# A change to a kernel

A Trainium2 kernel in raw Bass for eight cores. Each change is traced through the code before it is run; then its result is given, and at the end why.

## The inputs

From the reference program:

~~~python
kernel_name = 'mk_seq_preln_d1_jaxref_1024_7ed302'
def setup_inputs(seed: int = 0):
    np.random.seed(seed)
    _w = jnp.asarray
    def _L0_attn_setup():
        import jax, jax.numpy as jnp
        import numpy as np
        H = 16
        LN_EPS = 1e-05
        def _layernorm(x, g, b):
            mu = jnp.mean(x, axis=-1, keepdims=True)
            var = jnp.mean(jnp.square(x - mu), axis=-1, keepdims=True)
            return (x - mu) * jax.lax.rsqrt(var + LN_EPS) * g + b
        key = jax.random.key(seed)
        ks = jax.random.split(key, 4)
        B, T, D = (32, 1024, 1024)
        s = 1.0 / np.sqrt(D)
        return {'x': jax.random.normal(ks[0], (B, T, D), dtype=jnp.float32), 'ln_g': jnp.ones((D,), jnp.float32), 'ln_b': jnp.zeros((D,), jnp.float32), 'Wq': jax.random.normal(ks[1], (D, D), dtype=jnp.float32) * s, 'bq': jnp.zeros((D,), jnp.float32), 'Wk': jax.random.normal(ks[2], (D, D), dtype=jnp.float32) * s, 'bk': jnp.zeros((D,), jnp.float32), 'Wv': jax.random.normal(ks[3], (D, D), dtype=jnp.float32) * s, 'bv': jnp.zeros((D,), jnp.float32)}
    _L0_attn_in = _L0_attn_setup()
    def _L0_ffn_setup():
        import jax, jax.numpy as jnp
        import numpy as np
        DIM = 1024
        HIDDEN = 3072
        SCALE = 1.0 / 127.0
        def _dequant(w_int, dtype):
            return w_int.astype(dtype) * jnp.asarray(SCALE, dtype)
        key = jax.random.key(seed)
        k_x, k_g, k_u, k_d = jax.random.split(key, 4)
        x = jax.random.normal(k_x, (4, 2048, DIM), dtype=jnp.float32)
        w_gate = jax.random.randint(k_g, (HIDDEN, DIM), -127, 128, dtype=jnp.int32)
        w_up = jax.random.randint(k_u, (HIDDEN, DIM), -127, 128, dtype=jnp.int32)
        w_down = jax.random.randint(k_d, (DIM, HIDDEN), -127, 128, dtype=jnp.int32)
        return {'x': x, 'w_gate': w_gate, 'w_up': w_up, 'w_down': w_down}
    _L0_ffn_in = _L0_ffn_setup()
    _d = {
        "L0_attn_x": _L0_attn_in["x"],
        "L0_attn_ln_g": _L0_attn_in["ln_g"],
        "L0_attn_ln_b": _L0_attn_in["ln_b"],
        "L0_attn_Wq": _L0_attn_in["Wq"],
        "L0_attn_bq": _L0_attn_in["bq"],
        "L0_attn_Wk": _L0_attn_in["Wk"],
        "L0_attn_bk": _L0_attn_in["bk"],
        "L0_attn_Wv": _L0_attn_in["Wv"],
        "L0_attn_bv": _L0_attn_in["bv"],
        "L0_ffn_w_gate": _L0_ffn_in["w_gate"],
        "L0_ffn_w_up": _L0_ffn_in["w_up"],
        "L0_ffn_w_down": _L0_ffn_in["w_down"],
    }
    _x0 = _d["L0_attn_x"]
    _d["L0_attn_x"] = jax.random.normal(jax.random.fold_in(jax.random.key(seed), 1), (16, 2048, 1024), dtype=_x0.dtype)
    del _x0
    return _d
~~~

## The kernel

This version passes the check below. Parts that the changes do not touch are left out, as marked.

~~~python
import numpy as np
import concourse.bass as bass
import concourse.mybir as mybir
from concourse.bass_utils import run_bass_kernel_spmd
F32 = mybir.dt.float32
BF16 = mybir.dt.bfloat16
I32 = mybir.dt.int32
AF = mybir.ActivationFunctionType
AX = mybir.AxisListType
OP = mybir.AluOpType
NCORES = 8
T = 2048
D = 1024
HID = 3072
NSEQ = 2
TOK = NSEQ * T
NCH = TOK // 128
CPS = T // 128
# ... lines 19 to 27 stand in the diff
    def __init__(self, nc):
        self.nc = nc
        self.queue = {e: [] for e in self.ENGINES}
        self.count = {}
        self.handle = {}
        for name in self.SIGNAL.values():
            self._sem(name)
# ... lines 35 to 43 left out
    def op(self, eng, fn, *after, signal=True):
        if not signal:
            self.queue[eng].append((_flat(after), fn, None, 0))
            return None
        h, tok = self._bump(self.SIGNAL[eng], 1)
        self.queue[eng].append((_flat(after), fn, h, 1))
        return tok
    def dma(self, eng, sem, out, in_, *after):
        h, tok = self._bump("d_" + sem, 16)
        self.queue[eng].append((_flat(after), lambda e: e.dma_start(out=out, in_=in_), h, 16))
        return tok
# ... lines 55 to 72 left out
def _flat(tokens):
    out = []
    for t in tokens:
        if t is None:
# ... lines 77 to 79 left out
        else:
            out.append(t)
    return out
class Slots:
    def __init__(self, n):
        self.n = n
        self.free = [[] for _ in range(n)]
def build():
    nc = bass.Bass("TRN2", target_bir_lowering=False)
    def din(name, shape, dt=F32):
        return nc.dram_tensor(name, shape, dt, kind="ExternalInput").ap()
    def scratch(name, shape, dt):
        return nc.dram_tensor(name, shape, dt, kind="Internal").ap()
    x_in = din("x", [TOK, D])
    g_in = din("ln_g", [128, NDT])
    b_in = din("ln_b", [128, NDT])
    w_in = {w: din("W" + w, [NDT, 128, D]) for w in "qkv"}
# ... lines 97 to 110 stand in the diff
    s_m = scratch("s_m", [NSEQ, D], F32)
    arena = nc.alloc_sbuf_tensor("arena", [128, 207 * KB], mybir.dt.uint8)
    base = nc.lookup_mloc(arena).addr
    def A(name, shape, dt, kb):
        return nc.alloc_sbuf_tensor_at(name, shape, dt, offset=base + int(kb * KB)).ap()
    ident = A("ident_f", [128, 128], F32, 0)
    ones = A("ones", [128, 128], F32, 0.5)
    identb = A("ident_b", [128, 128], BF16, 1)
    st = A("st", [128, NCH, 12], F32, 1.25)
    st3 = A("st3", [128, NCH, 6], F32, 2.75)
# ... lines 121 to 126 left out
    bst = A("bst", [128, 2, 12], F32, 4)
    rq = A("rq", [128, 2, 16], F32, 4.25)
    mrow = A("mrow", [NDT, NSEQ, 128], F32, 4.5)
    att = A("att", [128, NSEQ, NDT, 130], F32, 8)
# ... lines 131 to 145 stand in the diff
    xt = A("xt", [128, 8, 2, NDT, 128], BF16, 128.5)
    x1 = A("x1", [128, 2, D], F32, 160.5)
    wkst = A("wkst", [128, NDT, D], F32, 84.5)
    t1 = A("t1", [128, D], F32, 168.5)
    hl1 = A("hl1", [128, 2, D], BF16, 172.5)
    bk_bc = A("bk_bc", [128, D], F32, 176.5)
    bv_bc = A("bv_bc", [128, D], F32, 180.5)
# ... lines 153 to 174 stand in the diff
    pfree = [[] for _ in range(8)]
    turn = [0]
    def next_bank():
        i = turn[0] % 4
        turn[0] += 1
        return i
    def mm(out, lhsT, rhs, start, stop, *after, signal=False):
        return P.op("tensor", lambda e: e.matmul(out, lhsT, rhs, start=start, stop=stop,
                                                 skip_group_check=True), *after, signal=signal)
    def group(pairs, *after, bank=None):
        i = next_bank() if bank is None else bank
        tok = None
        for n, (lhsT, rhs) in enumerate(pairs):
            last = n == len(pairs) - 1
            tok = mm(pb[i], lhsT, rhs, n == 0, last, *((list(after) + pfree[i]) if n == 0 else ()),
                     signal=last)
        return i, tok
    def dve(fn, *after):
        return P.op("vector", fn, *after)
    def act(fn, *after):
        return P.op("scalar", fn, *after)
    def pool(fn, *after):
        return P.op("gpsimd", fn, *after)
    xs = Slots(4)
    xtok = {}
    def load_x(c, i):
        xtok[c] = P.dma("sync", f"x{i}", xbuf(i), x_in[c * 128:(c + 1) * 128, :], xs.free[i])
    load_x(0, 0)
    c_id = P.dma("gpsimd", "c0", ident, ident_in[:, :])
# ... lines 204 to 208 left out
    def moments(src, dst, i, *after):
        a = dve(lambda e: e.bn_stats(out=bst[:, i, 0:6], in_=src[:, 0:512]), *after, bfree[i])
        b = dve(lambda e: e.bn_stats(out=bst[:, i, 6:12], in_=src[:, 512:1024]))
        g = dve(lambda e: e.bn_aggr(out=dst[:, 0:2],
                                    in_=bst[:, i, :].rearrange("p (g x) -> p g x", x=6)), a, b)
        bfree[i] = [g]
        return g
# ... lines 216 to 229 left out
    tfree = [[], []]
    hlfree = [[], []]
    def normal(src, scale, shift, j, *after):
        t, hl = tbuf[j], hlbuf[j]
        a = act(lambda e: e.activation(out=t, in_=src, func=AF.Identity, bias=shift, scale=scale),
                *after, tfree[j])
        b = dve(lambda e: e.tensor_copy(out=hl[:, 0], in_=t), a, hlfree[j])
        d = dve(lambda e: e.tensor_sub(out=hl[:, 1], in0=t, in1=hl[:, 0]), b)
        tfree[j] = [d]
        return a, d
    def turned(j, ready, dst, *after):
        hl = hlbuf[j]
        out = []
        for v in range(2):
            for k in range(NDT):
                tok = P.op("tensor", lambda e, v=v, k=k: e.transpose(
                    pbb[v][:, k * 128:(k + 1) * 128], hl[:, v, k * 128:(k + 1) * 128], identb),
                    *((ready, c_idb, pfree[6 + v]) if k == 0 else ()), signal=k == NDT - 1)
            flat = dst[:, v].rearrange("p a b -> p (a b)")
            if v == 0:
                m = act(lambda e, flat=flat, v=v: e.copy(flat, pbb[v]), tok, *after)
            else:
                m = dve(lambda e, flat=flat, v=v: e.tensor_copy(out=flat, in_=pbb[v]), tok, *after)
            pfree[6 + v] = [m]
            out.append(m)
        hlfree[j] = [tok]
        return out
# ... lines 257 to 260 left out
    def weight_pair(w, slot, k, buf, ld):
        hi = act(lambda e: e.activation(out=wsl[slot][:, 0, k, :], in_=buf, func=AF.Copy,
                                        scale=g_col[:, k:k + 1]), ld, c_g, wfree[slot])
        lo = dve(lambda e: e.scalar_tensor_tensor(out=wsl[slot][:, 1, k, :], in0=buf,
# ... lines 265 to 276 left out
    def weight_tile(w, slot, k):
        i = nst[0] % 2
        nst[0] += 1
        buf = stage[:, i, :]
# ... lines 281 to 283 left out
        stg.free[i] = [wtok[w][-1]]
    wsum = {}
    wtok = {w: [] for w in "qkv"}
    def bias_row(w, dst, src, banks=(None, None)):
        nonlocal accfree
        ld = P.dma("sync", "brow" + w, dst, src.partition_broadcast(128))
        out = []
        for h in range(2):
            hs = slice(h * 512, (h + 1) * 512)
            i, tok = group([(ones, acc[:, hs])], c_ones, wsum[w], bank=banks[h])
            m = dve(lambda e, i=i, hs=hs: e.tensor_add(out=dst[:, hs], in0=dst[:, hs], in1=pb[i]),
                    tok, ld)
            pfree[i] = [m]
            out.append(m)
        accfree = [tok]
        return out
    def bias_col(w):
        nonlocal accfree
        ld = P.dma("sync", "bqc", bq_in_col, bq_in[:, :])
        i = next_bank()
        for k in range(NDT):
            tok = mm(pb[i][:, k:k + 1], acc[:, k * 128:(k + 1) * 128], ones[:, 0:1], True, True,
                     *((wsum[w], pfree[i]) if k == 0 else ()), signal=k == NDT - 1)
        m = dve(lambda e: e.tensor_add(out=bq_col, in0=bq_in_col, in1=pb[i][:, 0:NDT]), tok, ld)
        pfree[i] = [m]
        accfree = [tok]
        return m
    def project(w, slot, tile, h, *after, bank=None):
        hs = slice(h * 512, (h + 1) * 512)
        pairs = []
        for k in range(NDT):
# ... lines 315 to 327 stand in the diff
    xstore = {}
    xready = {}
    kfree = [[], []]
    kstore = {}
# ... lines 332 to 335 left out
    def prep_a(c):
        sready[c] = stats(c, c % 4)
    def prep_b(c):
        s = st[:, c, :]
        a, nready[c] = normal(xbuf(c % 4), s[:, 7:8], s[:, 9:10], c % 2, sready[c][0])
        xs.free[c % 4] = [a]
    def prep_c(c):
        i = c % 8
        xready[c] = turned(c % 2, nready[c], xt[:, i], xts.free[i])
        xstore[c] = P.dma("gpsimd", f"xst{i}", s_xT[c],
                          xt[:, i].rearrange("p v a b -> p (v a b)"), xready[c])
    def max_done(s):
        out = []
        for h in range(2):
            i = next_bank()
            for j in range(4):
                k = 4 * h + j
                tok = P.op("tensor", lambda e, i=i, j=j, k=k: e.transpose(
                    pb[i][:, j * 128:(j + 1) * 128], kmax[:, s, k * 128:(k + 1) * 128], ident),
                    *((kmtok[s], c_id, pfree[i]) if j == 0 else ()), signal=j == 3)
            m = dve(lambda e, i=i, h=h: e.tensor_reduce(
                out=mcol[:, s, 4 * h:4 * h + 4], in_=pb[i].rearrange("p (a b) -> p a b", b=128),
                axis=AX.X, op=OP.max), tok)
# ... lines 359 to 364 left out
        pfree[i] = [m]
# ... lines 366 to 378 left out
    first = [next_bank(), next_bank()]
    for k in range(NDT):
# ... lines 381 to 385 left out
        for h in range(2):
            for n, (a, b) in enumerate(((0, 0), (0, 1), (1, 0))):
                tok = mm(pb[first[h]], xt[:, 0, a, k, :], wsl[0][:, b, k, h * 512:(h + 1) * 512],
                         k == 0 and n == 0, k == NDT - 1 and n == 2,
                         *((wtok["k"][k], xready[0]) if n == 0 else ()),
                         signal=k == NDT - 1 and n == 2)
# ... lines 392 to 408 left out
    klast = None
    for c in range(NCH):
# ... lines 411 to 416 left out
        ev = []
        for h in range(2):
            hs = slice(h * 512, (h + 1) * 512)
            pi, tok = early[c][h] if c in early else project("k", 0, xt[:, i], h, xready[c])
# ... lines 421 to 426 left out
        xts.free[i] = [tok, xstore[c]]
        klast = tok
# ... lines 429 to 444 left out
    kls = Slots(3)
    for i in range(3):
        kls.free[i] = []
    klk = {}
# ... lines 449 to 452 left out
    ekready = {}
    vready = {}
    attready = {}
    def load_k(c):
        i = c % 3
        klk[c] = P.dma("sync", f"kl{i}", kl[:, i, :], s_k[c * 128:(c + 1) * 128, :], kstore[c], kls.free[i])
# ... lines 459 to 468 left out
        kls.free[i] = [b]
# ... lines 470 to 473 left out
        ekready[c] = (b, estok)
    def attend(c):
        s, j = c // CPS, c % 2
        b0 = 4 + 2 * s
        for p in range(NDT):
            tok = mm(pb[b0 + p // 4][:, (p % 4) * 128:(p % 4 + 1) * 128],
# ... lines 480 to 482 left out
                     signal=p == NDT - 1)
# ... lines 484 to 488 left out
    def sums_done(s):
        nonlocal esfree
        i = next_bank()
        for p in range(NDT):
            tok = mm(pb[i][:, p:p + 1], esum[:, p * 128:(p + 1) * 128], ones[:, 0:1], True, True,
                     *((estok, c_ones, pfree[i]) if p == 0 else ()), signal=p == NDT - 1)
        esfree = [tok]
        r = dve(lambda e: e.reciprocal(out=rk[:, s, :], in_=pb[i][:, 0:NDT]), tok)
        pfree[i] = [r]
        rkready[s] = r
    def attend_done(s, last):
# ... lines 500 to 502 left out
        for n in range(2):
            for q in range(2):
                ps = slice(64 * q, 64 * q + 64)
                m = dve(lambda e, n=n, q=q, ps=ps: e.tensor_tensor(
                    out=att[ps, s, 4 * n:4 * n + 4, 64 * q:64 * q + 64],
                    in0=pb[b0 + n][ps, :].rearrange("p (a b) -> p a b", b=128)[:, :, 64 * q:64 * q + 64],
                    in1=rk[ps, s, 4 * n:4 * n + 4].unsqueeze(2).to_broadcast([64, 4, 64]),
                    op=OP.mult), r, last, c_att)
                out.append(m)
            pfree[b0 + n] = [out[-2], out[-1]]
        attready[s] = out
    for c in range(4):
        load_xt(32 + c, c)
# ... lines 516 to 521 stand in the diff
        if c + 4 < NCH:
            load_xt(32 + c + 4, c + 4)
        if c + 2 < NCH:
            load_k(c + 2)
        ev = []
        for h in range(2):
            hs = slice(h * 512, (h + 1) * 512)
            pi, tok = project("v", 1, xt[:, i], h, xready[c])
            m = dve(lambda e, pi=pi, hs=hs, c=c: e.tensor_add(
                out=vs[:, c % 2, hs], in0=pb[pi], in1=bv_bc[:, hs]), tok, c_bv, vfree[c % 2])
            pfree[pi] = [m]
            ev.append(m)
            if h == 0 and c > 0:
                attend(c - 1)
            if h == 0 and (c + 1) % CPS == 0:
                sums_done(c // CPS)
            if h == 0 and c + 1 < NCH:
                exps(c + 1)
        vready[c] = ev
        xts.free[i] = [tok]
        if 1 <= c <= NDT:
# ... lines 543 to 590 stand in the diff
        src = pb[b][:, 0:130 * m_].rearrange("p (a b) -> p a b", b=130)
        a = dve(lambda e: e.reciprocal(out=r.rearrange("p (a b) -> p a b", b=2), in_=src[:, :, 128:130]), tok)
        m = dve(lambda e: e.tensor_tensor(
            out=yt[:, 384 * n:384 * n + 128 * m_].rearrange("p (a l) -> p a l", l=64),
            in0=src[:, :, 0:128].rearrange("p a (h l) -> p a h l", l=64),
            in1=r.rearrange("p (a b) -> p a b", b=2).unsqueeze(3).to_broadcast([128, m_, 2, 64]),
            op=OP.mult), a, ytfree)
        pfree[b] = [m]
# ... lines 599 to 651 stand in the diff
            pairs = []
            for d in range(NDT):
                for a, v in ((0, 0), (0, 1), (1, 0)):
                    pairs.append((wsl[0][:, a, d, es], xt[:, s0:s0 + 4, v, d, :]))
            pi, tok = group(pairs, wtok["q"][-1], [xready[4 * b + j] for j in range(4)])
            i = nq % 3
            nq += 1
            m = act(lambda e, pi=pi, i=i, k=k: e.activation(out=qs[:, i, :], in_=pb[pi], func=AF.Exp,
                                                            bias=bq_col[:, k:k + 1]), tok, c_bq, qfree[i])
# ... lines 661 to 758 stand in the diff
    return nc
_NC_CACHE = {}
def kernel(**inputs):
    def arr(name, dt=np.float32):
        return np.asarray(inputs[name], dtype=dt)
    x = np.ascontiguousarray(arr("L0_attn_x"))
    B = x.shape[0]
    per = B // NCORES
    if "main" not in _NC_CACHE:
        _NC_CACHE["main"] = build()
    nc = _NC_CACHE["main"]
    def cols(v):
# ... lines 771 to 779 stand in the diff
        "Wq": wt("L0_attn_Wq"),
        "Wk": wt("L0_attn_Wk"),
        "Wv": wt("L0_attn_Wv"),
# ... lines 783 to 790 stand in the diff
    for c in range(NCORES):
        m = dict(common)
        m["x"] = np.ascontiguousarray(x[c * per:(c + 1) * per].reshape(per * x.shape[1], x.shape[2]))
        in_maps.append(m)
    res = run_bass_kernel_spmd(nc, in_maps, core_ids=list(range(NCORES)))
    out = np.concatenate([np.asarray(r["out"]) for r in res.results], axis=0)
    return out.reshape(B, x.shape[1], x.shape[2])
~~~

## The check

Each version is built for the chip and then run in the instruction-level simulator with its race detector on. The run must end, and the outputs must be finite and agree with the reference within bounds. A version can fail by a data race, a semaphore race, a deadlock, NaN or inf, wrong values, a read of memory that it has not written, or a refusal by the build. The simulator fills memory that was never written with NaN and refuses most reads of bytes that still belong to an earlier tile.

## Change 1, to the kernel above

~~~diff
--- before.py
+++ after.py
@@ -19,9 +19,22 @@
 NDT = D // 128
 NHC = HID // 128
 NBLK = TOK // 512
+NPAIR = NHC // 2
+NSB = TOK // 1024
 EPS = 1e-5
 QS = 1.0 / 127.0
 KB = 1024
+SEQ = (3, 2, 1, 5, 4, 7, 6)
+BANK = {3: "P", 2: "Q", 1: "R", 5: "P", 4: "Q", 7: "R", 6: "T"}
+ASUM = {1: (11, 22, OP.add), 2: (21, 22, OP.add), 5: (11, 12, OP.add),
+        6: (21, 11, OP.subtract), 7: (12, 22, OP.subtract)}
+BSUM = {1: (11, 22, OP.add), 3: (12, 22, OP.subtract), 4: (21, 11, OP.subtract),
+        6: (11, 12, OP.add), 7: (21, 22, OP.add)}
+APLAIN = {3: 11, 4: 22}
+BPLAIN = {2: 11, 5: 22}
+APLACE = {1: 0, 2: 1, 5: 2, 6: 3, 7: 4, 3: 5, 4: 6}
+BPLACE = {1: 0, 3: 1, 4: 2, 6: 3, 7: 4, 2: 5, 5: 6}
+WBLOCK = {11: 5, 22: 6, 12: 7, 21: 8}
 class Prog:
     ENGINES = ("sync", "gpsimd", "vector", "scalar", "tensor")
     SIGNAL = {"tensor": "te", "vector": "dv", "scalar": "ac", "gpsimd": "po"}
@@ -97,14 +110,15 @@
     bq_in = din("bq", [128, NDT])
     bk_in = din("bk", [D])
     bv_in = din("bv", [D])
-    wgu_in = din("wgu", [NHC, 128, 2 * D], I32)
-    wd_in = din("wd", [128, NHC * D], I32)
+    wgu_in = din("wgu", [NPAIR, 2, 128, 4 * 512], I32)
+    wd_in = din("wd", [NPAIR, 128, 4 * 512], I32)
     ident_in = din("ident", [128, 128])
     out_hbm = nc.dram_tensor("out", [TOK, D], F32, kind="ExternalOutput").ap()
-    s_wgu = scratch("s_wgu", [NHC, 128, 2 * D], BF16)
-    s_wd = scratch("s_wd", [128, NHC * D], BF16)
+    s_wgu = scratch("s_wgu", [NPAIR, 2, 128, 7 * 512], BF16)
+    s_wd = scratch("s_wd", [7, 128, NPAIR, 512], BF16)
     s_xT = scratch("s_xT", [NCH, 128, 2 * D], BF16)
-    s_hT = scratch("s_hT", [NCH, 128, 2 * D], BF16)
+    s_n = scratch("s_n", [NSB, 7, 4, 128, D], BF16)
+    s_g = scratch("s_g", [NCH // 2, 7, 128, NPAIR, 256], BF16)
     s_k = scratch("s_k", [TOK, D], F32)
     s_qT = scratch("s_qT", [NDT, 128, TOK], F32)
     s_h = scratch("s_h", [TOK, D], F32)
@@ -131,15 +145,19 @@
     x0 = A("x0", [128, 2, D], F32, 16.5)
     t0 = A("t0", [128, D], F32, 24.5)
     hl0 = A("hl0", [128, 2, D], BF16, 28.5)
-    ht = A("ht", [128, 2, NDT, 128], BF16, 32.5)
-    qc = A("qc", [128, 2, NDT, 128], F32, 36.5)
-    rb = A("rb", [128, D], F32, 44.5)
-    yt = A("yt", [128, D], F32, 48.5)
     kst = A("kst", [128, 2, D], F32, 32.5)
     kmax = A("kmax", [128, NSEQ, D], F32, 40.5)
     ek = A("ek", [128, 2, D], F32, 32.5)
     vs = A("vs", [128, 2, D], F32, 40.5)
     esum = A("esum", [128, D], F32, 48.5)
+    qc = A("qc", [128, 2, NDT, 128], F32, 24.5)
+    rb = A("rb", [128, D], F32, 32.5)
+    yt = A("yt", [128, D], F32, 36.5)
+    ty = A("ty", [128, D], F32, 40.5)
+    nb = A("nb", [128, 4, 512], F32, 44.5)
+    nsum = A("nsum", [128, 2, 512], F32, 116.5)
+    npr = A("npr", [128, 2, 2, 512], BF16, 120.5)
+    wb = [A(f"wb{i}", [128, 9, 512], BF16, kb) for i, kb in enumerate((160.5, 169.5, 16.5))]
     wsl = [A(f"w{i}", [128, 2, NDT, D], BF16, 52.5 + 32 * i) for i in range(2)]
     stage = A("stage", [128, 2, D], F32, 116.5)
     acc = A("acc", [128, D], F32, 124.5)
@@ -153,22 +171,21 @@
     m_bc = A("m_bc", [128, NSEQ, D], F32, 184.5)
     kl = A("kl", [128, 3, D], F32, 192.5)
     qs = A("qs", [128, 3, 512], F32, 192.5)
-    wd_a = A("wd_a", [128, 16, D], BF16, 52.5)
-    ring = A("ring", [128, 6, 2, NDT, 128], BF16, 84.5)
-    ost = A("ost", [128, 2, 512], F32, 108.5)
-    h1 = A("h1", [128, 2, D], F32, 112.5)
-    h_b = A("h_b", [128, 4, 2, 512], BF16, 120.5)
-    h_a = A("h_a", [128, 16, 2, 512], BF16, 128.5)
-    hx = A("hx", [128, 4, 2, NDT, 128], BF16, 160.5)
-    wd_b = A("wd_b", [128, 8, D], BF16, 176.5)
-    h_c = A("h_c", [128, 4, 2, 512], BF16, 192.5)
-    gt = A("gt", [128, 3, 512], F32, 200.5)
+    nx = [A(f"nx{i}", [128, 4, 2, 4, 128], BF16, 160.5 + 8 * i if i < 4 else 84.5 + 8 * (i - 4))
+          for i in range(7)]
+    ring = [A(f"ring{i}", [128, 7, 4, 128], BF16, kb) for i, kb in enumerate((108.5, 198.5, 52.5, 59.5))]
+    hf = A("hf", [128, 9, 512], F32, 66.5)
+    ho = A("ho", [128, 7, 4, 2, 128], BF16, 128.5)
+    ps = A("ps", [128, 2, 3, 512], F32, 142.5)
+    gt = [A(f"gt{i}", [128, 512], F32, kb) for i, kb in enumerate((124.5, 126.5, 154.5, 156.5))]
+    wdn = [A(f"wdn{i}", [128, NPAIR, 512], BF16, kb)
+           for i, kb in enumerate((16.5, 28.5, 40.5, 160.5, 172.5, 84.5, 96.5))]
+    hring = [A(f"hr{i}", [128, NPAIR, 2, 128], BF16, kb)
+             for i, kb in enumerate((108.5, 198.5, 116.5, 52.5, 58.5, 64.5, 70.5))]
+    h1 = [A(f"h1{i}", [128, 2, D], F32, kb) for i, kb in enumerate((184.5, 76.5))]
+    ost = A("ost", [128, 4, 512], F32, 128.5)
     def xbuf(i):
         return x0[:, i, :] if i < 2 else x1[:, i - 2, :]
-    def hid(hc):
-        return h_a[:, hc] if hc < 16 else (h_b[:, hc - 16] if hc < 20 else h_c[:, hc - 20])
-    def wdown(hc):
-        return wd_a[:, hc] if hc < 16 else wd_b[:, hc - 16]
     pb = [nc.alloc_psum_tensor(f"pb{i}", [128, 512], F32).ap() for i in range(8)]
     pbb = [pb[6 + v].bitcast(BF16) for v in range(2)]
     P = Prog(nc)
@@ -315,13 +332,33 @@
             for a, b in ((0, 0), (0, 1), (1, 0)):
                 pairs.append((tile[:, a, k, :], wsl[slot][:, b, k, hs]))
         return group(pairs, wtok[w][-1], *after, bank=bank)
-    cast = []
-    def cast_piece(n):
-        if n < NHC:
-            cast.append(P.dma("gpsimd", "cast", s_wgu[n], wgu_in[n]))
-        elif n < NHC + 12:
-            s = slice((n - NHC) * 2 * D, (n - NHC + 1) * 2 * D)
-            cast.append(P.dma("gpsimd", "cast", s_wd[:, s], wd_in[:, s]))
+    wbs = Slots(3)
+    wbl = {}
+    wbsum = {}
+    wgu_st = {}
+    wd_st = {}
+    NPIECE = 3 * NPAIR
+    def piece_load(n):
+        i = n % 3
+        src = wgu_in[n // 2, n % 2] if n < 2 * NPAIR else wd_in[n - 2 * NPAIR]
+        wbl[n] = P.dma("gpsimd", f"wb{i}", wb[i][:, 5:9, :].rearrange("p a b -> p (a b)"), src, wbs.free[i])
+    def piece_sum(n):
+        buf = wb[n % 3]
+        sums, place = (ASUM, APLACE) if n < 2 * NPAIR else (BSUM, BPLACE)
+        wbsum[n] = [dve(lambda e, m=m, a=a, b=b, op=op: e.tensor_tensor(
+            out=buf[:, place[m], :], in0=buf[:, WBLOCK[a], :], in1=buf[:, WBLOCK[b], :], op=op),
+            wbl[n], wbs.free[n % 3]) for m, (a, b, op) in sums.items()]
+    def piece_store(n):
+        i = n % 3
+        if n < 2 * NPAIR:
+            t = P.dma("sync", f"wbs{i}", s_wgu[n // 2, n % 2], wb[i][:, 0:7, :].rearrange("p a b -> p (a b)"),
+                      wbsum[n])
+            wgu_st[n] = t
+        else:
+            t = P.dma("sync", f"wbs{i}", s_wd[:, :, n - 2 * NPAIR, :].transpose([1, 0, 2]), wb[i][:, 0:7, :],
+                      wbsum[n])
+            wd_st[n - 2 * NPAIR] = t
+        wbs.free[i] = [t]
     sready = {}
     nready = {}
     xts = Slots(8)
@@ -516,6 +553,10 @@
     for c in range(2):
         load_k(c)
     exps(0)
+    kend = [klast, kfree[0], kfree[1], tfree, hlfree, ev, xs.free]
+    for i in range(3):
+        wbs.free[i] = kend
+    piece_load(0)
     c_bq = None
     for c in range(NCH):
         i = c % 8
@@ -543,48 +584,56 @@
             weight_tile("q", 0, c - 1)
         if c == NDT + 1:
             c_bq = bias_col("q")
-        if c % 2 == 0:
-            cast_piece(c)
-            cast_piece(c + 1)
+        for n in range(max(c, 2 * c - 28), max(c + 1, 2 * c - 26)):
+            if n + 1 < NPIECE:
+                piece_load(n + 1)
+            piece_sum(n)
+            if n > 0:
+                piece_store(n - 1)
+    piece_store(NPIECE - 1)
     attend(NCH - 1)
     vlast = tok
-    cast_piece(32)
-    cast_piece(33)
-    cast_piece(34)
-    cast_piece(35)
+    klast3 = list(kls.free[0]) + list(kls.free[1]) + list(kls.free[2])
+    vend = [vlast, vready[NCH - 1], klast3]
     qstore = {}
     hstore = {}
-    htstore = {}
     qcs = Slots(2)
     qcl = {}
     rbfree = []
     ytfree = []
-    htfree = []
+    tyfree = []
+    nbfree = []
     rbtok = {}
     yparts = {}
-    hready = {}
-    n3 = {}
-    first_y = [True]
-    def y_load(c):
-        nonlocal rbfree
-        i = c % 2
-        extra = [attready[1], ekready[NCH - 1][1]] if first_y[0] else []
-        first_y[0] = False
-        load_x(c, i)
+    yorder = [8 * b + 4 * h + j for b in range(NSB) for j in range(4) for h in range(2)]
+    ystart = [attready[1], ekready[NCH - 1][1], vend, wbs.free]
+    ysl = {c: n % 2 for n, c in enumerate(yorder)}
+    nstore = {}
+    nbtok = {}
+    nsfree = [[ystart], [ystart]]
+    npfree = [[ystart], [ystart]]
+    nread = []
+    def y_fetch(c):
+        i = ysl[c]
+        extra = ystart if c in yorder[:2] else []
+        xtok[c] = P.dma("sync", f"x{i}", x0[:, i, :], x_in[c * 128:(c + 1) * 128, :], xs.free[i], extra)
         qcl[c] = P.dma("sync", f"qc{i}", qc[:, i], s_qT[:, :, c * 128:(c + 1) * 128].transpose([1, 0, 2]),
                        [qstore[(k, c // 4)] for k in range(NDT)], qcs.free[i], extra)
-        rbtok[c] = act(lambda e: e.activation(out=rb, in_=xbuf(i), func=AF.Identity,
+    def y_base(c):
+        nonlocal rbfree
+        i = ysl[c]
+        rbtok[c] = act(lambda e: e.activation(out=rb, in_=x0[:, i, :], func=AF.Identity,
                                               bias=st[:, c, 8:9], scale=st[:, c, 10:11]),
-                       xtok[c], sready[c], rbfree, extra)
+                       xtok[c], sready[c], rbfree, ystart if c == yorder[0] else [])
         xs.free[i] = [rbtok[c]]
         yparts[c] = []
     def y_part(c, n):
         nonlocal ytfree
-        s, i = c // CPS, c % 2
-        b = 4 + n % 2
-        ps = range(3 * n, min(3 * n + 3, NDT))
-        m_ = len(ps)
-        for j, p in enumerate(ps):
+        s, i = c // CPS, ysl[c]
+        b = 6 + n % 2
+        heads = range(3 * n, min(3 * n + 3, NDT))
+        m_ = len(heads)
+        for j, p in enumerate(heads):
             tok = mm(pb[b][:, j * 130:(j + 1) * 130], qc[:, i, p, :], att[:, s, p, :], j == 0, True,
                      *((qcl[c], attready[s], pfree[b]) if j == 0 else ()), signal=j == m_ - 1)
         r = rq[:, n % 2, 0:2 * m_]
@@ -599,53 +648,128 @@
         yparts[c].append(m)
         if n == 2:
             qcs.free[i] = [tok]
+    ytok = {}
     def y_sum(c):
-        nonlocal ytfree, rbfree
+        nonlocal ytfree
         m = pool(lambda e: e.tensor_add(out=rb, in0=rb, in1=yt), yparts[c], rbtok[c])
         ytfree = [m]
-        hready[c] = m
+        ytok[c] = m
         hstore[c] = P.dma("gpsimd", "hst", s_h[c * 128:(c + 1) * 128, :], rb, m)
+    def y_var(c):
+        s = st3[:, c, :]
+        g = moments(rb, s, ysl[c], ytok[c])
+        ytok[c] = dve(lambda e: e.tensor_scalar_add(out=s[:, 2:3], in0=s[:, 1:2], scalar1=EPS), g)
+    def y_root(c):
+        s = st3[:, c, :]
+        ytok[c] = act(lambda e: e.activation(out=s[:, 3:4], in_=s[:, 2:3], func=AF.Sqrt), ytok[c])
+    def y_scale(c):
+        s = st3[:, c, :]
+        q = dve(lambda e: e.reciprocal(out=s[:, 4:5], in_=s[:, 3:4]), ytok[c])
+        ytok[c] = dve(lambda e: e.tensor_scalar(out=s[:, 5:6], in0=s[:, 4:5], scalar1=s[:, 0:1],
+                                                scalar2=-1.0, op0=OP.mult, op1=OP.mult), q)
     def y_norm(c):
         nonlocal rbfree
         s = st3[:, c, :]
-        g = moments(rb, s, c % 2, hready[c])
-        v = dve(lambda e: e.tensor_scalar_add(out=s[:, 2:3], in0=s[:, 1:2], scalar1=EPS), g)
-        r = act(lambda e: e.activation(out=s[:, 3:4], in_=s[:, 2:3], func=AF.Sqrt), v)
-        q = dve(lambda e: e.reciprocal(out=s[:, 4:5], in_=s[:, 3:4]), r)
-        n = dve(lambda e: e.tensor_scalar(out=s[:, 5:6], in0=s[:, 4:5], scalar1=s[:, 0:1], scalar2=-1.0,
-                                          op0=OP.mult, op1=OP.mult), q)
-        a, n3[c] = normal(rb, s[:, 4:5], s[:, 5:6], 0, n)
+        a = act(lambda e: e.activation(out=ty, in_=rb, func=AF.Identity, bias=s[:, 5:6], scale=s[:, 4:5]),
+                ytok[c], tyfree)
+        ytok[c] = a
         rbfree = [a, hstore[c]]
     def y_turn(c):
-        nonlocal htfree
-        ev = turned(0, n3[c], ht, htfree)
-        htstore[c] = P.dma("gpsimd", "htst", s_hT[c], ht.rearrange("p v a b -> p (v a b)"), ev)
-        htfree = [htstore[c]]
-    def y_steps(c):
-        def four():
-            y_sum(c)
-            y_norm(c)
-        def five():
-            if c + 1 < NCH:
-                y_load(c + 1)
-        return [lambda: y_part(c, 0), lambda: y_part(c, 1), lambda: y_part(c, 2), four, five,
-                lambda: y_turn(c)]
-    qfree = [[klk[NCH - 3 + i]] for i in range(3)]
-    for i in range(3):
-        qfree[i] = list(kls.free[0]) + list(kls.free[1]) + list(kls.free[2])
+        nonlocal tyfree
+        toks = []
+        for h in range(2):
+            for k in range(4):
+                tok = P.op("tensor", lambda e, h=h, k=k: e.transpose(
+                    pb[6 + h][:, k * 128:(k + 1) * 128], ty[:, (4 * h + k) * 128:(4 * h + k + 1) * 128], ident),
+                    *((ytok[c], c_id, pfree[6 + h]) if k == 0 else ()), signal=k == 3)
+            toks.append(tok)
+        tyfree = [tok]
+        ytok[c] = toks
+    def y_blocks(c):
+        half = c % 8 // 4
+        for h in range(2):
+            m = act(lambda e, h=h: e.copy(nb[:, 2 * half + h, :], pb[6 + h]), ytok[c][h], nbfree)
+            pfree[6 + h] = [m]
+            nbtok[(half, h)] = m
+    nblock = {11: 0, 21: 1, 12: 2, 22: 3}
+    def y_product(b, j, n):
+        nonlocal nbfree, nread
+        i = n % 2
+        if n < 7:
+            m = SEQ[n]
+            ready = list(nbtok.values())
+            if m in BSUM:
+                x, y, op = BSUM[m]
+                src = nsum[:, i, :]
+                ready = dve(lambda e: e.tensor_tensor(out=src, in0=nb[:, nblock[x], :],
+                                                      in1=nb[:, nblock[y], :], op=op), ready, nsfree[i])
+            else:
+                src = nb[:, nblock[BPLAIN[m]], :]
+            hi = act(lambda e: e.copy(npr[:, i, 0, :], src), ready, npfree[i])
+            nread.append((src, hi, ready))
+        if n > 0:
+            whole, hi, ready = nread.pop(0)
+            k = (n - 1) % 2
+            lo = dve(lambda e: e.tensor_sub(out=npr[:, k, 1, :], in0=whole, in1=npr[:, k, 0, :]), hi, ready,
+                     npfree[k])
+            nsfree[k] = [lo, hi]
+            nstore[(b, n - 1, j)] = P.dma("gpsimd", f"npr{k}", s_n[b, n - 1, j],
+                                          npr[:, k].rearrange("p v t -> p (v t)"), lo)
+            npfree[k] = [nstore[(b, n - 1, j)]]
+            nbfree = [lo, hi]
+    def y_steps(b):
+        out = []
+        for n, c in enumerate(yorder[8 * b:8 * b + 8]):
+            g = 8 * b + n
+            nxt = yorder[g + 1] if g + 1 < NCH else None
+            def begin(c=c, nxt=nxt):
+                if nxt is not None:
+                    y_fetch(nxt)
+                y_part(c, 0)
+            def norm(c=c, nxt=nxt):
+                y_norm(c)
+                if nxt is not None:
+                    y_base(nxt)
+            out += [begin, lambda c=c: y_part(c, 1), lambda c=c: y_part(c, 2), lambda c=c: y_sum(c),
+                    lambda c=c: y_var(c), lambda c=c: y_root(c), lambda c=c: y_scale(c), norm,
+                    lambda c=c: y_turn(c), lambda c=c: y_blocks(c)]
+            if n % 2 == 1:
+                out += [lambda j=n // 2, m=m: y_product(b, j, m) for m in range(8)]
+        return out
+    class Steps:
+        def __init__(self, steps, calls):
+            self.steps, self.calls, self.done, self.turn = steps, calls, 0, 0
+        def __call__(self):
+            self.turn += 1
+            upto = min(len(self.steps), len(self.steps) * self.turn // self.calls)
+            while self.done < upto:
+                self.steps[self.done]()
+                self.done += 1
+    rfree = [[vend], [vend], [], []]
+    rld = {}
+    def load_ring(n):
+        i = n % 4
+        k = n % (2 * NPAIR)
+        rld[n] = P.dma("sync", f"ring{i}", ring[i].rearrange("p m a b -> p (m a b)"), s_wgu[k // 2, k % 2],
+                       wgu_st[k], rfree[i])
+    nxfree = [[vend, wbs.free] for _ in range(7)]
+    nxld = {}
+    def load_nx(b, n):
+        nxld[(b, n)] = P.dma("sync", f"nx{n}", nx[n].rearrange("p j v a t -> p j (v a t)"),
+                             s_n[b, n].transpose([1, 0, 2]), [nstore[(b, n, j)] for j in range(4)], nxfree[n])
+    qfree = [[klast3] for _ in range(3)]
     nq = 0
     def load_q_block(b):
         for j in range(4):
             load_xt(64 + 4 * b + j, 4 * b + j)
     load_q_block(0)
     load_q_block(1)
-    steps = []
+    fill = None
     for b in range(NBLK):
-        if b == 4:
-            y_load(0)
-            for c in range(4):
-                f = y_steps(c)
-                steps += [f[0], f[1], f[2], f[3], f[4], None, f[5], None]
+        if b == 2:
+            y_fetch(yorder[0])
+            y_base(yorder[0])
+            fill = Steps(y_steps(0), 44)
         s0 = 4 * (b % 2)
         for k in range(NDT):
             es = slice(k * 128, (k + 1) * 128)
@@ -661,98 +785,210 @@
             pfree[pi] = [m]
             qstore[(k, b)] = P.dma("gpsimd", f"qst{i}", s_qT[k, :, b * 512:(b + 1) * 512], qs[:, i, :], m)
             qfree[i] = [qstore[(k, b)]]
-            if steps:
-                f = steps.pop(0)
-                if f is not None:
-                    f()
+            if fill:
+                fill()
         for j in range(4):
             xts.free[s0 + j] = [tok]
         if b + 2 < NBLK:
             load_q_block(b + 2)
     qlast = tok
-    wlast = cast[-1]
-    rfree = [[vlast] for _ in range(6)]
-    rld = {}
-    def load_ring(n):
-        i = n % 6
-        rld[n] = P.dma("sync", f"ring{i}", ring[:, i].rearrange("p g a b -> p (g a b)"), s_wgu[n % NHC],
-                       wlast, rfree[i])
-    hxfree = []
-    hxld = {}
-    def load_hx(b):
-        hxld[b] = [P.dma("sync", f"hx{j}", hx[:, j].rearrange("p v a b -> p (v a b)"), s_hT[4 * b + j],
-                         htstore[4 * b + j], hxfree) for j in range(4)]
-    for n in range(6):
-        load_ring(n)
-    load_hx(0)
-    steps = [f for c in range(4, NCH) for f in y_steps(c)]
-    wdl = [P.dma("sync", "wda", wd_a.rearrange("p a b -> p (a b)"), s_wd[:, 0:16 * D], wlast, qlast),
-           P.dma("sync", "wdb", wd_b.rearrange("p a b -> p (a b)"), s_wd[:, 16 * D:], wlast)]
+    rfree[2] = [qlast]
+    rfree[3] = [qlast]
+    load_ring(0)
+    load_ring(1)
+    for n in range(7):
+        load_nx(0, n)
+    load_ring(2)
+    load_ring(3)
+    bank6 = [0]
+    psfree = [[qlast, qfree], [qlast, qfree]]
+    nset = [0]
+    def strassen(pairs_of, after_of, use12, use21, use11, use22, step):
+        k = nset[0] % 2
+        nset[0] += 1
+        s3, s2, s1 = ps[:, k, 0, :], ps[:, k, 1, :], ps[:, k, 2, :]
+        free = psfree[k]
+        bank, tok, kept = {}, {}, {}
+        for m in SEQ:
+            r = BANK[m]
+            first = r not in bank
+            if first:
+                bank[r] = bank6[0] % 6
+                bank6[0] += 1
+            i = bank[r]
+            pairs = pairs_of(m)
+            for n, (lhsT, rhs) in enumerate(pairs):
+                last = n == len(pairs) - 1
+                t = mm(pb[i], lhsT, rhs, first and n == 0, last,
+                       *((after_of(m), pfree[i] if first else kept[r]) if n == 0 else ()), signal=last)
+            tok[m] = t
+            if m == 3:
+                kept[r] = act(lambda e, i=i: e.copy(s3, pb[i]), t, free)
+            elif m == 2:
+                kept[r] = act(lambda e, i=i: e.copy(s2, pb[i]), t, free)
+                diff = pool(lambda e: e.tensor_sub(out=s3, in0=s3, in1=s2), kept["P"], kept["Q"])
+            elif m == 1:
+                kept[r] = act(lambda e, i=i: e.copy(s1, pb[i]), t, free)
+                both = pool(lambda e: e.tensor_add(out=s1, in0=s1, in1=s3), kept["R"], diff)
+            elif m == 5:
+                p_read = use12(i, t)
+            elif m == 4:
+                q_read = use21(i, t)
+                a = dve(lambda e, i=i: e.tensor_add(out=s2, in0=pb[i], in1=s3), t, diff)
+                b = dve(lambda e, j=bank["P"]: e.tensor_sub(out=s2, in0=s2, in1=pb[j]), a, tok[5])
+                pfree[bank["P"]] = [p_read, b]
+                pfree[i] = [q_read, a]
+            elif m == 7:
+                c = dve(lambda e, i=i: e.tensor_add(out=s2, in0=pb[i], in1=s2), t, b)
+                pfree[i] = [c]
+                u11 = use11(s2, c)
+            else:
+                c = dve(lambda e, i=i: e.tensor_add(out=s1, in0=pb[i], in1=s1), t, both)
+                pfree[i] = [c]
+                u22 = use22(s1, c)
+            step(m, t)
+        psfree[k] = [u11, u22, a, both]
+    hblock = {11: 0, 12: 1, 21: 2, 22: 3}
+    hffree = [[] for _ in range(9)]
+    hofree = [[] for _ in range(7)]
+    gtfree = [[qfree], [qfree], [qfree], [qfree]]
+    gstore = {}
+    lastmm = [None]
+    wdl = {}
+    hld = {}
+    hrfree = [[] for _ in range(7)]
+    def load_down(n, *after):
+        wdl[n] = P.dma("sync", f"wdn{n}", wdn[n].rearrange("p a b -> p (a b)"),
+                       s_wd[BPLACE[SEQ[n]]].rearrange("p a b -> p (a b)"), list(wd_st.values()), *after)
+    def load_hr(n):
+        j, k = divmod(n, 7)
+        hld[n] = P.dma("sync", f"hr{n % 7}", hring[n % 7].rearrange("p a v t -> p (a v t)"),
+                       s_g[j, k].rearrange("p a b -> p (a b)"),
+                       [gstore[(j // 4, p, k)] for p in range(NPAIR)], hrfree[n % 7])
+    for b in range(NSB):
+        fill = Steps(y_steps(b + 1), 150) if b + 1 < NSB else None
+        if b == NSB - 1:
+            yend = [nsfree, npfree, nbfree, tyfree, ytfree, rbfree, qcs.free, xs.free]
+            for n in range(3):
+                load_down(n, yend)
+            hrfree[2] = yend
+        for p in range(NPAIR):
+            n = (b * NPAIR + p) * 2
+            gtok = {}
+            htok = {}
+            def operands(n):
+                return lambda m: [(ring[n % 4][:, APLACE[m], k, :], nx[SEQ.index(m)][:, :, v, k, :])
+                                  for k in range(4) for v in range(2)]
+            def silu(q, t, src, *after):
+                gtok[q] = act(lambda e: e.activation(out=gt[q], in_=src, func=AF.Silu, scale=QS), t, gtfree[q],
+                              *after)
+                return gtok[q]
+            def gated(q, t, src):
+                htok[q] = dve(lambda e: e.scalar_tensor_tensor(
+                    out=hf[:, q, :], in0=src, scalar=QS, in1=gt[q], op0=OP.mult, op1=OP.mult),
+                    t, gtok[q], hffree[q])
+                gtfree[q] = [htok[q]]
+                return htok[q]
+            def step(m, t):
+                lastmm[0] = t
+                if fill:
+                    fill()
+                if p == NPAIR - 1 and step.u == 1:
+                    nxfree[SEQ.index(m)] = [t]
+                    if b + 1 < NSB:
+                        load_nx(b + 1, SEQ.index(m))
+            for u, use in enumerate((silu, gated)):
+                step.u = u
+                strassen(operands(n + u), lambda m, n=n + u: (rld[n], nxld[(b, SEQ.index(m))]),
+                         lambda i, t: use(2, t, pb[i]), lambda i, t: use(1, t, pb[i]),
+                         lambda src, t: use(0, t, src), lambda src, t: use(3, t, src), step)
+                rfree[(n + u) % 4] = [lastmm[0]]
+                if n + u + 4 < 2 * NPAIR * NSB:
+                    load_ring(n + u + 4)
+            reads = {q: [] for q in range(4)}
+            for k, m in enumerate(SEQ):
+                if m in ASUM:
+                    x, y, op = ASUM[m]
+                    x, y = hblock[x], hblock[y]
+                    q = 4 + list(ASUM).index(m)
+                    src = hf[:, q, :]
+                    ready = pool(lambda e, src=src, x=x, y=y, op=op: e.tensor_tensor(
+                        out=src, in0=hf[:, x, :], in1=hf[:, y, :], op=op), htok[x], htok[y], hffree[q])
+                    reads[x].append(ready)
+                    reads[y].append(ready)
+                else:
+                    q = hblock[APLAIN[m]]
+                    src = hf[:, q, :]
+                    ready = htok[q]
+                src = src.rearrange("p (j t) -> p j t", t=128)
+                hi = act(lambda e, src=src, k=k: e.copy(ho[:, k, :, 0, :], src), ready, hofree[k])
+                lo = dve(lambda e, src=src, k=k: e.tensor_sub(out=ho[:, k, :, 1, :], in0=src,
+                                                              in1=ho[:, k, :, 0, :]), hi, ready, hofree[k])
+                if q >= 4:
+                    hffree[q] = [lo]
+                else:
+                    reads[q].append(lo)
+                gstore[(b, p, k)] = P.dma(
+                    "gpsimd", f"ho{k}", s_g[4 * b:4 * b + 4, k, :, p, :].transpose([1, 0, 2]),
+                    ho[:, k].rearrange("p j v t -> p j (v t)"), lo)
+                hofree[k] = [gstore[(b, p, k)]]
+            for q in range(4):
+                hffree[q] = reads[q]
+    hend = [lastmm[0], hffree, hofree, gtfree, psfree]
+    hrfree[0] = [rfree[0]]
+    hrfree[1] = [rfree[1]]
+    for i in range(3, 7):
+        hrfree[i] = hend
     h1s = Slots(2)
+    h1s.free = [hend, hend]
     h1ld = {}
-    def load_h1(c):
-        i = c % 2
-        h1ld[c] = P.dma("sync", f"h1{i}", h1[:, i, :], s_h[c * 128:(c + 1) * 128, :], hstore[c], h1s.free[i])
-    gfree = [[], [], []]
-    hfree = [qlast, qfree[0], qfree[1], qfree[2]]
-    ofree = [[], []]
+    ofree = [hend, hend, hend, hend]
     outs = []
-    for b in range(NBLK):
-        hready_b = {}
-        for hc in range(NHC):
-            n = b * NHC + hc
-            gi = n % 3
-            banks = []
-            for u in range(2):
-                pairs = []
-                for k in range(NDT):
-                    for v in range(2):
-                        pairs.append((ring[:, n % 6, u, k, :], hx[:, :, v, k, :]))
-                banks.append(group(pairs, rld[n], hxld[b]))
-                if u == 0:
-                    sg = act(lambda e, gi=gi, i=banks[0][0]: e.activation(
-                        out=gt[:, gi, :], in_=pb[i], func=AF.Silu, scale=QS), banks[0][1], gfree[gi])
-                    pfree[banks[0][0]] = [sg]
-            rfree[n % 6] = [banks[1][1]]
-            mu = dve(lambda e, gi=gi, i=banks[1][0]: e.scalar_tensor_tensor(
-                out=gt[:, gi, :], in0=pb[i], scalar=QS, in1=gt[:, gi, :], op0=OP.mult, op1=OP.mult),
-                banks[1][1], sg)
-            pfree[banks[1][0]] = [mu]
-            dst = hid(hc)
-            hi = act(lambda e, gi=gi, dst=dst: e.copy(dst[:, 0], gt[:, gi, :]), mu, hfree)
-            lo = dve(lambda e, gi=gi, dst=dst: e.tensor_sub(out=dst[:, 1], in0=gt[:, gi, :], in1=dst[:, 0]), hi)
-            gfree[gi] = [lo]
-            hready_b[hc] = lo
-            if n + 6 < NBLK * NHC:
-                load_ring(n + 6)
-            if steps:
-                steps.pop(0)()
-        hxfree = [banks[1][1]]
-        if b == 0:
-            load_h1(0)
-            load_h1(1)
-        if b + 1 < NBLK:
-            load_hx(b + 1)
-        for tc in range(4):
-            c = 4 * b + tc
-            for half in range(2):
-                hs = slice(half * 512, (half + 1) * 512)
-                pairs = []
-                for hc in range(NHC):
-                    for v in range(2):
-                        pairs.append((hid(hc)[:, v, tc * 128:(tc + 1) * 128], wdown(hc)[:, hs]))
-                pi, tok = group(pairs, [hready_b[hc] for hc in range(NHC)], wdl)
-                m = dve(lambda e, pi=pi, half=half, c=c, hs=hs: e.scalar_tensor_tensor(
-                    out=ost[:, half, :], in0=pb[pi], scalar=QS, in1=h1[:, c % 2, hs],
-                    op0=OP.mult, op1=OP.add), tok, h1ld[c], ofree[half])
-                pfree[pi] = [m]
-                o = P.dma("gpsimd", f"out{half}", out_hbm[c * 128:(c + 1) * 128, hs], ost[:, half, :], m)
-                ofree[half] = [o]
-                outs.append(o)
-            h1s.free[c % 2] = [m]
-            if c + 2 < NCH:
-                load_h1(c + 2)
-        hfree = [tok]
+    def load_h1(j):
+        i = j % 2
+        for h in range(2):
+            c = 8 * (j // 4) + 4 * h + j % 4
+            h1ld[(j, h)] = P.dma("sync", f"h1{i}{h}", h1[i][:, h, :], s_h[c * 128:(c + 1) * 128, :],
+                                 hstore[c], h1s.free[i])
+    for n in range(3):
+        load_hr(n)
+    load_down(3, hend)
+    load_hr(3)
+    load_down(4, hend)
+    load_hr(4)
+    load_down(5, hend)
+    load_hr(5)
+    load_down(6, hend)
+    load_hr(6)
+    load_h1(0)
+    load_h1(1)
+    for j in range(NCH // 2):
+        last = []
+        def write(q, t, src, j=j):
+            h, w = q // 2, q % 2
+            c = 8 * (j // 4) + 4 * h + j % 4
+            ws = slice(w * 512, (w + 1) * 512)
+            m = dve(lambda e: e.scalar_tensor_tensor(out=ost[:, q, :], in0=src, scalar=QS,
+                                                     in1=h1[j % 2][:, h, ws], op0=OP.mult, op1=OP.add),
+                    t, h1ld[(j, h)], ofree[q])
+            o = P.dma("gpsimd", f"out{q}", out_hbm[c * 128:(c + 1) * 128, ws], ost[:, q, :], m)
+            ofree[q] = [o]
+            outs.append(o)
+            last.append(m)
+            return m
+        def step(m, t, j=j):
+            n = 7 * j + SEQ.index(m)
+            hrfree[n % 7] = [t]
+            if n + 7 < 7 * (NCH // 2):
+                load_hr(n + 7)
+        strassen(lambda m, j=j: [(hring[SEQ.index(m)][:, p, v, :], wdn[SEQ.index(m)][:, p, :])
+                                 for p in range(NPAIR) for v in range(2)],
+                 lambda m, j=j: (hld[7 * j + SEQ.index(m)], wdl[SEQ.index(m)]),
+                 lambda i, t: write(1, t, pb[i]), lambda i, t: write(2, t, pb[i]),
+                 lambda src, t: write(0, t, src), lambda src, t: write(3, t, src), step)
+        h1s.free[j % 2] = last
+        if j + 2 < NCH // 2:
+            load_h1(j + 2)
     P.op("sync", lambda e: e.nop(), outs, signal=False)
     with nc.Block() as block:
         P.emit(block)
@@ -771,9 +1007,12 @@
         return np.ascontiguousarray(v.reshape(NDT, 128).T)
     def wt(name):
         return np.ascontiguousarray(arr(name).T).reshape(NDT, 128, D)
-    gu = np.stack([arr("L0_ffn_w_gate", np.int32), arr("L0_ffn_w_up", np.int32)])
-    gu = gu.reshape(2, NHC, 128, NDT, 128).transpose(1, 4, 0, 3, 2)
-    wd = arr("L0_ffn_w_down", np.int32).reshape(D, NHC, 128).transpose(2, 1, 0)
+    def blocks(w):
+        w = w.reshape(2, NPAIR, 128, 2, 4, 128).transpose(0, 3, 1, 5, 4, 2)
+        return np.stack([w[0, 0], w[1, 1], w[0, 1], w[1, 0]], axis=2)
+    gu = np.stack([blocks(arr("L0_ffn_w_gate", np.int32)), blocks(arr("L0_ffn_w_up", np.int32))], axis=1)
+    wd = arr("L0_ffn_w_down", np.int32).T.reshape(2, NPAIR, 128, 2, 512)
+    wd = np.stack([wd[0, :, :, 0], wd[1, :, :, 1], wd[0, :, :, 1], wd[1, :, :, 0]], axis=2)
     common = {
         "ln_g": cols(arr("L0_attn_ln_g")),
         "ln_b": cols(arr("L0_attn_ln_b")),
@@ -783,8 +1022,8 @@
         "bq": cols(arr("L0_attn_bq")),
         "bk": arr("L0_attn_bk"),
         "bv": arr("L0_attn_bv"),
-        "wgu": np.ascontiguousarray(gu).reshape(NHC, 128, 2 * D),
-        "wd": np.ascontiguousarray(wd).reshape(128, NHC * D),
+        "wgu": np.ascontiguousarray(gu).reshape(NPAIR, 2, 128, 4 * 512),
+        "wd": np.ascontiguousarray(wd).reshape(NPAIR, 128, 4 * 512),
         "ident": np.eye(128, dtype=np.float32),
     }
     in_maps = []
~~~

### Trace

**1. Hunks.**
- Constants: Strassen tables, `NPAIR`=12, `NSB`=4.
- DRAM: reshaped weights; `s_n`, `s_g` replace `s_hT`.
- SBUF: `qc`, `rb`, `yt` moved; `ty`, `nb`, `nsum`, `npr`, `wb` added.
- FFN buffers `nx`, `ring`, `hf`, `ho`, `ps`, `gt`, `wdn`, `hring`, `h1`, `ost`.
- `piece_load/sum/store`, semaphores `wb{i}`, `wbs{i}`.
- `kend`; pieces issued inside the V loop.
- y steps split, banks 6/7, `y_product`, `Steps`, `load_ring`, `load_nx`.
- `strassen` on banks 0–5; gate/up loop; down loop.
- Host block layouts.

**2. Space.** `ring1` starts at 198.5 KiB = 203264 and holds 7·4·128·2 = 7168 bytes, ending at 210432. `hr1` ends at 203264+6144 = 209408. The arena is 207·1024 = 211968. Both fit.

**3. Piece loop.** c=0…27 gives n=c, c=28 gives 28,29, c=31 gives 34,35: all 36 pieces. Does `piece_load(n+1)` overwrite live rows? Its slot is (n−2)%3; the store of n−2 was issued one trip earlier and set `wbs.free[i] = [t]`, and that store waits on `wbsum`. `wb1` spans 169.5–178.5 and covers part of `bk_bc` (176.5); the first use waits on `kend`, which holds the last K-pass `ev`. The int32→bf16 load is on `gpsimd`, the queue that may cast. Sums reach at most ±254, exact in bf16.

**4. Build-time lookups.** `yorder` starts 0,4,1,5; at b=2 `qstore[(k,0)]` and `[(k,1)]` exist. `y_steps` has 8·10+4·8 = 112 steps, finished after 44 of the 48 calls. The fetch of chunk 8 is step 95, call 38, in b=6, long after `qstore[(k,2)]`. In the FFN there are 168 calls per block and steps end at call 150; `load_nx(b+1, …)` starts at call 162, so `nstore` is complete. Every wait names a token emitted earlier, so no cycle forms. The nested-list branch of `_flat` is left out.

**5. y buffers over older tenants.** `x0` and `qc` overlap `wb2` (16.5–25.5); the first two fetches wait on `ystart`, which holds `wbs.free`. `rb`, `ty`, `nb` overlap `ek`, `vs`, `esum`; they are first written by ScalarE after `y_base(yorder[0])` waited on `ystart` with `attready[1]`. `nsum`/`npr` (over `stage`) start from `[ystart]`. Banks 6,7: `y_part` 6,7,6, then `y_turn` waits `pfree[6 + h]`, `y_blocks` resets it. One engine at a time.

**6. `y_product`.** n=0 (m=3) writes `nsum[0]`, hi into `npr[0]`. n=1 (plain) writes `npr[1]`, then lo and store of slot 0, setting `nsfree[0]`, `npfree[0]`. n=2 reuses slot 0 behind both. n=7 only finishes product 6 and leaves `nbfree = [lo, hi]`, which the next `y_blocks` waits on. Each `npr{k}` store follows its predecessor's completion, so its counts are unambiguous.

**7. Algebra.** P = M3+M5 = C12, Q = M2+M4 = C21. `s3` = M3−M2, `s1` = M1+M3−M2, plus M6 gives C22. `s2` = Q+`s3`−P = M4−M5, plus R = M1+M7 gives C11. Host stacking 11,22,12,21 matches `WBLOCK`; plain blocks land at places 5,6 as `APLACE`/`BPLACE` expect. `nb[2 * half + h]` gives `nblock[21]`=1. `use12` writes q=2 (hidden half 1, token half 2), which is `hblock[21]` once the matrix is read as tokens × hidden. `write(1)` has h=0, w=1, that is C12. The values are consistent.

**8. Accumulation flags.** m=5 adds into P with `start` false after `kept["P"]`. No other group starts in that bank in between: sets take banks 0–3, then 4,5,0,1, each first matmul behind `pfree[i]`. Every VectorE op has at most one PSUM input, and `diff`, `both` on GpSimd touch only `ps` in SBUF.

**9. PSUM readers in the gate pass.** First set: b=0, p=0, u=0, `use` = `silu`, P=0, Q=1, R=2, T=3. At m=4:
`q_read = use21(i, t)` is `act(... activation(out=gt[q], in_=src ...), t, gtfree[q])` with `src = pb[1]`.
`a = dve(... tensor_add(out=s2, in0=pb[i], in1=s3), t, diff)` reads `pb[1]` too.
Does anything order the two? `q_read` waits on `t` and `qfree`. `a` waits on `t` and `diff`; `diff` follows only `kept["P"]` and `kept["Q"]`, ScalarE instructions earlier than `q_read`. Neither waits on the other, and both are released by the same matmul token. They meet only afterwards in `pfree[i] = [q_read, a]`. The Trainium skill, "PSUM — Partial Sum Buffer", states that two engines on one bank and quadrant at once collide, a ScalarE read against a VectorE read included, and that colliding readers mostly get wrong data. Both reads cover all 128 partitions. The suspicion stands: an unordered bank conflict, repeated in all 48 gate sets.

**10. Bank P, same set.** `p_read` is ScalarE reading `pb[0]`; `b = dve(... in1=pb[j]), a, tok[5])` reads it without waiting on `p_read`. The eight matmuls of m=4 separate them in time, but no semaphore does: a second unordered pair. In the up pass and the down pass both readers are VectorE, so no cross-engine pair arises there.

**11. FFN reuse.** `nx0–3` (160.5–192.5) wait `vend`, `wbs.free`; `nx4–6`, `ring0` over `wsl[1]` wait `vlast`; `ring1` over `kl` waits `klast3`; `ring2/3` wait `qlast`. Ring reloads wait `rfree = [lastmm[0]]`. `gated` waits `hffree[q]`, holding the GpSimd sums and `lo`; `hi` waits `hofree[k]`. `psfree[k] = [u11, u22, a, both]` covers the three `ps` rows.

**12. Down phase.** `wdn0–2` (16.5–52.5) and `hr2` wait `yend`, formed after the last y step. `hr0/hr1` wait the last readers of `ring0/ring1`; `hr3–6`, `wdn3–6`, `h1`, `ost` wait `hend`. `load_hr(n + 7)` follows `hrfree[n % 7] = [t]`; j=15 loads nothing further. Each `h1{i}{h}` and `out{q}` semaphore has one DMA in flight.

**13. Weighing.** Layouts, algebra, space and SBUF handovers close. The one open fault is the ScalarE and VectorE read of `pb[1]` in step 9, unordered on every schedule and met in the first `strassen` call; step 10 is its weaker twin. The forecast is a PSUM bank conflict reported as a race. The remaining chance of a pass rests on the detector not counting a read against a read.

Verdict before the run: it fails with a data race (chance of passing: 36 in 100).

### Result

The version failed with a data race.

~~~text
PsumBankConflict: PSUM bank conflict (core 0): DVE READ(pb1) and the earlier Activation READ(pb1) both use PSUM bank 1, partitions 0-31, and nothing orders them: the earlier instruction is Activation instruction #292 and engine DVE is only synchronized with Activation instructions through #289.
Prior Instruction I-10851 : ACT Activation out=[dt.float32@gt1_105_set:[[512, 128], [1, 512]]] in=[dt.float32@pb1_set:[[512, 128], [1, 512]], 0, 0.007874015748031496, 0] func=ActivationFunctionType.Silu  update:S[ac]++1
Current Instruction I-5993 : DVE TensorTensor out=[dt.float32@ps_103_set+512:[[3072, 128], [1, 512]]] in=[dt.float32@pb1_set:[[512, 128], [1, 512]], dt.float32@ps_103_set:[[3072, 128], [1, 512]]] op=AluOpType.add  update:S[dv]++1
~~~

## Trying a fix

Step 9 found this: `pb1` is bank Q of the first gate set, Activation #292 is `q_read` (`gt1`, `Silu`), and the DVE add is `a`, synchronized only through #289, the `s2` copy behind `diff`. Step 10's twin on `pb[0]`, `p_read` against `b`, needs the same missing wait.

~~~diff
--- before.py
+++ after.py
@@ -835,6 +835,6 @@
             elif m == 4:
                 q_read = use21(i, t)
-                a = dve(lambda e, i=i: e.tensor_add(out=s2, in0=pb[i], in1=s3), t, diff)
-                b = dve(lambda e, j=bank["P"]: e.tensor_sub(out=s2, in0=s2, in1=pb[j]), a, tok[5])
+                a = dve(lambda e, i=i: e.tensor_add(out=s2, in0=pb[i], in1=s3), t, diff, q_read)
+                b = dve(lambda e, j=bank["P"]: e.tensor_sub(out=s2, in0=s2, in1=pb[j]), a, tok[5], p_read)
                 pfree[bank["P"]] = [p_read, b]
                 pfree[i] = [q_read, a]
~~~

Now `a` starts after `q_read` and `b` after `p_read`, so no bank has two unordered readers. No cycle arises: each `silu` waits on matmul tokens and on `gtfree`, whose VectorE tokens stand earlier in that queue; in the up and down passes the added tokens are earlier VectorE ones. Space and counts stay unchanged. The remaining risk is a second fault in the FFN or down phase, which the stopped run had not reached; a pass is likely. Chance of passing: 82 in 100.

The patched version passed the check.

The run confirms that the two added waits pass the check, and no further fault showed; the patched version was not run on a chip. The patch cures the fault: in the gate sets it puts ScalarE's read of a bank before VectorE's. "Step 10's twin on `pb[0]` ... needs the same missing wait" overstates: with the first edit, `b` follows `a` and so `q_read`, which comes after `p_read` on ScalarE. The second edit adds no order there, and no run tested either alone. "each `silu` waits on matmul tokens" holds for `p_read` and `q_read` alone: those of `use11` and `use22` wait on the VectorE token `c`, and `gtfree` at first holds the `qst` stores. These tokens too are emitted earlier, so still no cycle arises.

## Why change 1 failed

The rule is in the Trainium skill, "PSUM — Partial Sum Buffer": two engines on one bank and quadrant at once collide, reads against reads included, and colliding readers mostly get wrong data. A chip could be harmed too, since once `diff` is done one token releases both reads. Before the change each FFN product had a bank with a single reader, ScalarE for gate and VectorE for up and down, whose token in `pfree` held the next matmul group.

The trace in hindsight. Step 9 decided it. The result settles the doubt of step 13: the detector counts a read against a read on one bank. Step 10's pair had no order in the failing version either; it was never reported, because the run stopped at step 9's pair. Step 4 rested on the left-out branch of `_flat`, and steps 3 and 5 on K-pass and `attend` lines that are left out.

To carry over. When a change lets two engines access one PSUM bank on the same 32-partition quadrant, reads included, resolve callbacks such as `use` to their engine for each pass. Check that one access waits for the other, directly or through a chain of waits, because sharing the matmul's token does not order them.
